# A change to a kernel

A Trainium2 kernel in Tile. Each change is traced through the code before it is run; then its result is given, and at the end why.

## The inputs

From the reference program:

~~~python
kernel_name = 'mk_gnn_resnorm_d1_gnn_r8_658456'
_drawn_inputs = setup_inputs
def setup_inputs(seed: int=0):
    np.random.seed(seed)
    _w = jnp.asarray
    def _rec_inputs():
        import jax
        import jax.numpy as jnp
        _gk = jax.random.key(seed)
        x = -0.0005121 + 1.001 * jax.random.normal(jax.random.fold_in(_gk, 1), (12500, 64), jnp.float32)
        src = jax.random.randint(jax.random.fold_in(_gk, 2), (400000,), 0, 12500, jnp.int32)
        dst = jnp.minimum((12500 * jax.random.uniform(jax.random.fold_in(_gk, 3), (400000,)) ** 2.0).astype(jnp.int32), 99999)
        _o = jnp.argsort(dst, stable=True)
        src = src[_o]
        dst = dst[_o]
        edge_attr_64 = -9.77346e-05 + 0.999888 * jax.random.normal(jax.random.fold_in(_gk, 12), (400000, 64), jnp.float32)
        return (x, src, dst, edge_attr_64)
    x, src, dst, edge_attr_64 = _rec_inputs()
    def _L0_gnn_setup():
        import jax, jax.numpy as jnp
        import numpy as np
        N_NODES = 6250
        N_EDGES = 100000
        NDIM_IN = 64
        EDIM = 64
        NDIM_OUT = 64
        key = jax.random.key(seed)
        ks = jax.random.split(key, 8)
        def xav(k, shape):
            fan_in, fan_out = (shape[0], shape[-1])
            std = np.sqrt(2.0) * np.sqrt(2.0 / (fan_in + fan_out))
            return jax.random.normal(k, shape, dtype=jnp.float32) * std
        return {'nfeats': jax.random.normal(ks[0], (N_NODES, NDIM_IN), dtype=jnp.float32), 'efeats': jax.random.normal(ks[1], (N_EDGES, EDIM), dtype=jnp.float32), 'W_ne': xav(ks[2], (NDIM_IN + EDIM, NDIM_OUT)), 'W_attn': xav(ks[3], (2 * NDIM_IN + EDIM, 1)), 'b_attn': jnp.zeros((1,), dtype=jnp.float32), 'W_out': xav(ks[4], (NDIM_IN + NDIM_OUT, NDIM_OUT)), 'src': jax.random.randint(ks[5], (N_EDGES,), 0, N_NODES, dtype=jnp.int64 if jax.config.jax_enable_x64 else jnp.int32), 'dst': jax.random.randint(ks[6], (N_EDGES,), 0, N_NODES, dtype=jnp.int64 if jax.config.jax_enable_x64 else jnp.int32)}
    _L0_gnn_all = _L0_gnn_setup()
    _L0_gnn_in = {k: v for k, v in _L0_gnn_all.items() if k in ('W_ne', 'W_attn', 'b_attn', 'W_out')}
    del _L0_gnn_all
    return {'x': x, 'src': src, 'dst': dst, 'edge_attr_64': edge_attr_64, 'L0_gnn_W_ne': _L0_gnn_in['W_ne'], 'L0_gnn_W_attn': _L0_gnn_in['W_attn'], 'L0_gnn_b_attn': _L0_gnn_in['b_attn'], 'L0_gnn_W_out': _L0_gnn_in['W_out']}
def setup_inputs(seed=0):
    import zlib
    import numpy as np
    out = dict(_drawn_inputs(seed))
    spreads = {}
    factors = {}
    for name, (base, spread) in spreads.items():
        noise = np.random.default_rng([zlib.crc32(name.encode()), seed]).standard_normal(out[name].shape)
        drawn = base * np.exp(spread * noise) if base else spread * noise
        out[name] = jnp.asarray(drawn.astype(out[name].dtype))
    for name, factor in factors.items():
        out[name] = (out[name] * factor).astype(out[name].dtype)
    return out
~~~

## The kernel

This version passes the check below. Parts that the changes do not touch are left out, as marked.

~~~python
from contextlib import ExitStack, nullcontext
import concourse.bass as bass
import concourse.tile as tile
from concourse import mybir
from concourse.bass import ds
from concourse.masks import make_identity
from concourse._compat import with_exitstack
F32 = mybir.dt.float32
I32 = mybir.dt.int32
AF = mybir.ActivationFunctionType
OP = mybir.AluOpType
AX = mybir.AxisListType
P = 128
T = 4
GE = P * T
# ... lines 16 to 21 left out
S = 48
BG = 32
BIG = 6
LOWS = 6
SG = 4
BS = 16
DO = BS + 1
HQ = 4
EW = 65
ZB = 8
ROUNDS = (12, 12, 12, 12, 12, 15, 13)
DB = len(ROUNDS)
EACHS = ((88, 3),)
EACH = EACHS[0][1]
CHUNKS = ((12, 2), (6, 5), (3, 11), (1, 1))
NODS = ((18, 2), (36, 3), (60, 4), (88, 5))
FIT = 5
ND = 16
HC = 8
NOD = NODS[-1][1]
DBL = 2
HB = 4
# ... lines 44 to 50 left out
def sorted_path(ctx, tc, x, dst, idx, edge, w_ne, w_attn, b_attn, w_out, out, flag):
    nc = tc.nc
    N, D = x.shape
    E = edge.shape[0]
    NB = (N + P - 1) // P
# ... lines 56 to 62 left out
    const = ctx.enter_context(tc.tile_pool(name="const", bufs=1))
    dram = ctx.enter_context(tc.tile_pool(name="dram", bufs=1, space=bass.MemoryType.DRAM))
# ... lines 65 to 68 left out
    ones_col = const.tile([P, 1], F32, name="ones_col")
# ... lines 70 to 72 left out
    DG = sum(ROUNDS)
    BD = max(ROUNDS)
# ... lines 75 to 85 left out
    NK = len(sizes)
# ... lines 87 to 89 left out
    def nodes_of(g):
        return next(n for upto, n in NODS if g < upto)
# ... lines 92 to 95 left out
    def kept_at(g):
        d = round_of(g)
        return g - begins[d] + d % 2 * BD
# ... lines 99 to 103 left out
    d3s = [const.tile([P, P + 2], I32, name=f"edges_of{i}") for i in range(2)]
# ... lines 105 to 118 left out
    table = dram.tile([NB * P, EW], F32, name="table")
    SD = (NB * P + 2 * S - 1) // S * S
    sdflat = dram.tile([SD], F32, name="sdflat")
    wins = [dram.tile([P, S], F32, name=f"wins{k}") for k in range((NG + P - 1) // P)]
    d0i = const.tile([1, NG], I32, name="d0i")
    lates = const.tile([P, NK], F32, name="lates")
    d0b = const.tile([P, NG], I16, name="d0b")
    fars = const.tile([P, NK + len(spans) + 1], F32, name="fars")
    nc.vector.memset(fars, 0.0)
    ups = const.tile([P, NK], F32, name="ups")
    earlies = const.tile([P, NK + 4], F32, name="earlies")
    nc.vector.memset(earlies, 0.0)
    both = const.tile([P, D], F32, name="both")
# ... lines 132 to 140 stand in the diff
    s_src = const.tile([P, NB], F32, name="s_src")
    low, place = (const.tile([P, T, DG], F32, name=n) for n in ("low", "place"))
    high, slot_ = (const.tile([P, T, DG], BF16, name=n) for n in ("high", "slot_"))
    y_dense = const.tile([P, T, 2 * BD], F32, name="y_dense")
    kept = const.tile([P, T, 2 * BD], F32, name="kept")
    outer = const.tile([1, 1], I32, name="outer")
    nc.vector.memset(outer, -1)
    accd = const.tile([P, DN + ND], F32, name="accd")
    nc.vector.memset(accd, 0.0)
    acce = const.tile([P, DN + NOD], F32, name="acce")
    nc.vector.memset(acce, 0.0)
    edge_both = const.tile([P, D], F32, name="edge_both")
    dn = const.tile([1, DG + 1], I32, name="dn")
    rel = const.tile([1, DG], I32, name="rel")
    counts = const.tile([P, NB, ND], F32, name="counts")
    own = const.tile([P, HC], F32, name="own")
    nc.vector.tensor_reduce(own, ident.rearrange("p (h n) -> p h n", n=ND), axis=AX.X, op=OP.add)
    node = const.tile([P, ND], F32, name="node")
    nc.vector.tensor_reduce(node, ident.rearrange("p (h n) -> p n h", n=ND), axis=AX.X, op=OP.add)
    meet = const.tile([1, 2], I32, name="meet")
# ... lines 161 to 164 left out
    feats = loop.enter_context(tc.tile_pool(name="feats", bufs=ZB))
    tiny = loop.enter_context(tc.tile_pool(name="tiny", bufs=2))
    psum = loop.enter_context(tc.tile_pool(name="psum", bufs=2, space=bass.MemoryType.PSUM))
    def cut(bank, *widths):
        at, out_ = 0, []
        for w in widths:
            out_.append(bank[:, at:at + w])
            at += w
        assert at <= 512
        return out_
    fixed = psum.tile([P, 512], F32, name="fixed", bufs=1)
    slots, w_edge, alpha, win, ysum, scrap = cut(fixed, S, D, T * BG, SG * S, SG * T, 8)
    w_edge = w_edge.unsqueeze(1)
    alpha0 = alpha
    alpha = alpha.rearrange("p (t g) -> p t g", t=T)
    win = win.rearrange("p (g s) -> p g s", g=SG)
    ysum = ysum.rearrange("p (g t) -> p g t", g=SG)
    soft = psum.tile([P, 512], F32, name="soft", bufs=1)
    yraw, ev, scan1, scan2 = cut(soft, T * BG, P, P, P)
    yraw = yraw.rearrange("p (t g) -> p t g", t=T)
    lines = psum.tile([P, 512], F32, name="lines", bufs=1)
    ends, ini, pp, w_src = cut(lines, 2 * P, 8, T * BS, D)
# ... lines 187 to 194 stand in the diff
        nc.sync.dma_start(out=srcs, in_=idx[0:DG].rearrange("g p c -> p g c"))
        return srcs
    def dense_places(srcs):
        ids = srcs[:, :, 0:T].rearrange("p g t -> p t g")
        for to, by, op in ((low, P - 1, OP.bitwise_and), (high, 7, OP.logical_shift_right)):
            parted = pre.tile([P, T, DG], I32, name="parted")
            nc.vector.tensor_scalar(parted, ids, by, None, op0=op)
            nc.scalar.activation(to, parted, AF.Copy)
        ends_ = pre.tile([P, T, DG], F32, name="ends_", bufs=1)
        nc.scalar.activation(ends_, srcs[:, :, T:2 * T].rearrange("p g t -> p t g"), AF.Copy)
        nc.vector.tensor_tensor(slot_, ends_, d0b[:, 0:DG].unsqueeze(1).to_broadcast([P, T, DG]), op=OP.subtract)
        for i, (a, b) in enumerate(spans):
            at, c, many = slice(a, b), slice(NK + i, NK + i + 1), nodes_of(a)
            to = slot_[:, :, at]
# ... lines 209 to 220 stand in the diff
        last = g0 + G == NG
        if last:
            nc.vector.memset(srcs, 0)
            nc.sync.dma_start(out=srcs[0:RP, G - 1], in_=idx[NG - 1, P - RP:P])
        for a in range(0, G - last, SG if k == 0 else G):
            b = min(a + (SG if k == 0 else G), G - last)
            nc.sync.dma_start(out=srcs[:, a:b], in_=idx[g0 + a:g0 + b].rearrange("g p c -> p g c"))
        return srcs
    def as_floats(k, srcs):
        G = sizes[k]
        nc.scalar.activation(pp[:, :, 0:G], srcs[:, 0:G, T:2 * T].rearrange("p g t -> p t g"), AF.Copy)
    def slots_of(k):
        g0, G = starts[k], sizes[k]
        drel = chunks.tile([P, T, BG], F32, name="drel", bufs=3)
        nc.vector.tensor_tensor(drel[:, :, 0:G], pp[:, :, 0:G],
                                d0b[:, g0:g0 + G].unsqueeze(1).to_broadcast([P, T, G]), op=OP.subtract)
# ... lines 237 to 239 left out
        nc.vector.tensor_reduce(fars[:, k:k + 1], drel[:, :, 0:G], axis=AX.XY, op=OP.max)
        nc.vector.tensor_scalar(fars[:, k:k + 1], fars[:, k:k + 1], 1.0 - widths[k], None, op0=OP.add)
        return drel
    def edges(g0, n):
        ze = feats.tile([P, SG, T, D], F32, name="ze", bufs=3)
# ... lines 245 to 252 left out
    def gather(g0, n, srcs, b0, plain):
        zx = feats.tile([P, SG, T, EW + D], F32, name="zx")
        for g in range(n):
            for t in range(T):
                r = RP if g0 + g == NG - 1 else P
                at = srcs[0:r, g0 + g - b0, t:t + 1]
# ... lines 259 to 277 left out
    def scores(g0, n, zx, drel, b0, plain):
# ... lines 279 to 284 left out
        pr = feats.tile([P, SG, T, D], F32, name="pr", bufs=1)
        nc.vector.tensor_tensor(pr[0:r, 0:n], ze[0:r, 0:n],
                                w_edge[0:r].unsqueeze(1).to_broadcast([r, n, T, D]), op=OP.mult)
        nc.vector.tensor_reduce(ysum[0:r, 0:n], pr[0:r, 0:n], axis=AX.X, op=OP.add)
        if plain:
            nc.vector.tensor_tensor(pr[:, 0:n], zx[:, 0:n, :, 1:EW],
                                    w_src.unsqueeze(1).unsqueeze(1).to_broadcast([P, n, T, D]), op=OP.mult)
            nc.vector.tensor_reduce(zx[:, 0:n, :, 0], pr[:, 0:n], axis=AX.X, op=OP.add)
        nc.vector.tensor_tensor(ysum[0:r, 0:n], ysum[0:r, 0:n], zx[0:r, 0:n, :, 0], op=OP.add)
        hot = work.tile([P, SG, T, S], BF16, name="hot", bufs=HB)[:, :, :, 0:Sk]
        nc.vector.tensor_tensor(
            hot[0:r, 0:n], slots[0:r, 0:Sk].unsqueeze(1).unsqueeze(1).to_broadcast([r, n, T, Sk]),
            drel[0:r, :, b:b + n].rearrange("p t g -> p g t").unsqueeze(3).to_broadcast([r, n, T, Sk]),
            op=OP.is_equal)
        at = pr[:, :, :, 0:Sk]
        nc.vector.tensor_tensor(at[0:r, 0:n], hot[0:r, 0:n],
                                win[0:r, 0:n, 0:Sk].unsqueeze(2).to_broadcast([r, n, T, Sk]), op=OP.mult)
        sdst = tiny.tile([P, SG, T], F32, name="sdst")
        nc.vector.tensor_reduce(sdst[0:r, 0:n], at[0:r, 0:n], axis=AX.X, op=OP.add)
        nc.vector.tensor_tensor(yraw[0:r, :, b:b + n].rearrange("p t g -> p g t"), ysum[0:r, 0:n], sdst[0:r, 0:n], op=OP.add)
        return hot
    def dense_edges(g0, n, name, by_group):
        to = work.tile([P, EACH * T, D], F32, name=name, bufs=1)
        of = edge[g0 * GE:(g0 + n) * GE, :]
        if by_group:
            to = to.rearrange("p (g t) f -> p g t f", t=T)
            nc.sync.dma_start(out=to[:, 0:n].rearrange("p g t f -> p g (t f)"),
                              in_=of.rearrange("(g p t) f -> p g (t f)", g=n, t=T))
        else:
            for g in range(n):
                at = (to[:, g // 2 * 2 * T:(g // 2 * 2 + 2) * T].rearrange("p (t g) f -> p t g f", g=2)[:, :, g % 2, :]
                      if g // 2 * 2 + 1 < n else to[:, g * T:(g + 1) * T])
                nc.sync.dma_start(out=at, in_=of[g * GE:(g + 1) * GE, :].rearrange("(p t) f -> p t f", t=T))
        return to
    def look_loads(g0, n):
        many = nodes_of(g0)
        wrow = tiny.tile([P, EACH, NOD], F32, name="wrow_d", bufs=1)[:, :, 0:many]
        nc.sync.dma_start(out=wrow[:, 0:n], in_=wins[0][g0:g0 + n, 0:many].unsqueeze(0).to_broadcast([P, n, many]))
        return dense_edges(g0, n, "ed", True), wrow
# ... lines 324 to 345 stand in the diff
        assert many == nodes_of(g0 + n - 1)
        pr = feats.tile([P, SG, T, D], F32, name="pr", bufs=1)
        total = tiny.tile([P, 2, EACH, T], F32, name="total")[:, :, 0:n]
        nc.vector.tensor_tensor(pr[:, 0:n], ed[:, 0:n], w_edge.unsqueeze(1).to_broadcast([P, n, T, D]), op=OP.mult)
        nc.vector.tensor_reduce(total[:, 0], pr[:, 0:n], axis=AX.X, op=OP.add)
        at = pr[:, 0].rearrange("p t f -> p (t f)")[:, 0:n * T * many].rearrange("p (g t n) -> p g t n", g=n, n=many)
        nc.vector.tensor_tensor(at, slots[:, 0:many].unsqueeze(1).unsqueeze(1).to_broadcast([P, n, T, many]),
                                slot_[:, :, g0:g0 + n].rearrange("p t g -> p g t").unsqueeze(3).to_broadcast([P, n, T, many]),
                                op=OP.is_equal)
        nc.vector.tensor_tensor(at, at, wrow[:, 0:n].unsqueeze(2).to_broadcast([P, n, T, many]), op=OP.mult)
# ... lines 356 to 371 stand in the diff
        for t in range(T):
            hi = big().rearrange("l p t -> l (p t)")[:, 0:wide]
            nc.scalar.activation(hi, places[:, 0:wide], AF.Square, bias=place[:, t, g:g + 1])
            nc.scalar.activation(hi, hi, AF.Relu, scale=-1.0, bias=1.0)
            lows.append(work.tile([P, P], F32, name="lows", bufs=LOWS))
            nc.vector.tensor_scalar(lows[t], count_, low[:, t, g:g + 1], kept[:, t, kept_at(g):kept_at(g) + 1],
                                    op0=OP.is_equal, op1=OP.mult)
            highs.append(hi)
# ... lines 380 to 392 stand in the diff
            rel[0:1, g:g + 1], engines=(EngineType.DVE,), min_val=0, max_val=ND - nodes_of(g),
            skip_runtime_bounds_check_because=within)
# ... lines 395 to 403 stand in the diff
        w = w.rearrange("p (t g n) -> p t g n", t=T, n=many)
        for j in range(n):
            nc.vector.tensor_tensor(w[:, :, j], slots[:, 0:many].unsqueeze(1).to_broadcast([P, T, many]),
                                    slot_[:, :, g0 + j:g0 + j + 1].to_broadcast([P, T, many]), op=OP.is_equal)
            nc.vector.tensor_tensor(w[:, :, j], w[:, :, j],
                                    kept[:, :, kept_at(g0 + j):kept_at(g0 + j) + 1].to_broadcast([P, T, many]), op=OP.mult)
        return w
    def node_of(g):
        _, vs = nc.values_load_multi_w_load_instructions(
# ... lines 413 to 421 stand in the diff
            if h + 1 < n:
                steps = [(of[:, t * 2 * D:(t + 1) * 2 * D], w[:, t, h:h + 2]) for t in range(T)]
            else:
                steps = [(of[:, t * D:(t + 2) * D], w[:, t:t + 2, h]) for t in range(0, T, 2)]
            for i, (rows_, cols) in enumerate(steps):
                nc.tensor.matmul(z[:, h:h + 2], rows_, cols, start=(i == 0), stop=(i + 1 == len(steps)), skip_group_check=True)
        return g0, n, z
    def edge_sum(g0, n, z):
        for c in range(n + n % 2):
            of = slice(c % 2 * D, (c % 2 + 1) * D)
            at = acce[of, ds(node_of(g0 + min(c, n - 1)), nodes_of(g0))]
            nc.vector.tensor_tensor(at, at, z[of, c, :], op=OP.add)
    def node_products(g0):
        pairs = psum.tile([P, SG, P], F32, name="pg", bufs=4).rearrange("p a b -> p (a b)")
        for h0 in range(0, NB, HC):
            m = min(HC, NB - h0)
            nc.tensor.matmul(pairs[0:m * ND, 0:m * D], counts[:, h0:h0 + m, :].rearrange("l h n -> l (h n)"),
                             xall[:, h0:h0 + m, 1:EW], start=(h0 == 0), stop=(h0 + m == NB), skip_group_check=True)
        return g0, pairs
    def node_pick(g0, pairs):
        pr = feats.tile([P, SG, T, D], F32, name="pr", bufs=1)
        mine = pr[:, 0:2].rearrange("p g t f -> p (g t) f")
        nc.vector.tensor_tensor(mine, pairs.rearrange("p (h f) -> p h f", f=D),
                                own.unsqueeze(2).to_broadcast([P, HC, D]), op=OP.mult)
        sums_ = work.tile([P, D], F32, name="sums_", bufs=1)
        nc.vector.tensor_reduce(sums_, mine.rearrange("p h f -> p f h"), axis=AX.X, op=OP.add)
# ... lines 448 to 456 stand in the diff
        nc.vector.tensor_tensor(at, at, z, op=OP.add)
    def in_order(row):
        return row.rearrange("o (g h) -> o h g", h=HQ)
    def to_line(line, col):
        nc.tensor.transpose(in_order(line), col, ident)
    def to_col(col, line):
        nc.tensor.transpose(col, line, ident[0:1, 0:1])
    def turned(table_):
        line = tiny.tile([1, 2, P], F32, name="line", bufs=1)
        nc.scalar.activation(line.rearrange("o k (h g) -> o k h g", h=HQ),
                             table_[:, :, 0:P].rearrange("o k (g h) -> o k h g", h=HQ), AF.Copy)
        for i in range(2):
            to_col(ini[:, i:i + 1], line[:, i, :])
    def neighbours(k, d=None):
        g0, G = starts[k], sizes[k]
# ... lines 472 to 476 left out
        rows_ = [(0, g0, n)] if d is None else [(0, g0, n), (DO, begins[d], ROUNDS[d])]
        for to, g0, n in rows_:
            for h in range(HQ):
                r0 = 0
                if g0 == 0 and h == 0:
                    nc.sync.dma_start(out=d3[to:to + 1, 0:1], in_=outer)
                    nc.sync.dma_start(out=d3[to:to + 1, 1:P + 2], in_=dst[0:P + 1].unsqueeze(0))
                    r0 = 1
                if n > r0:
                    at = dst[(g0 + r0) * GE + h * P - 1:(g0 + r0) * GE + h * P]
                    nc.sync.dma_start(out=d3[h * BG + to + r0:h * BG + to + n, :],
                                      in_=bass.AP(at.tensor, at.offset, [[GE, n - r0], [1, P + 2]]))
        if last:
            nc.sync.dma_start(out=d3[G - 1:G, 0:P + 1], in_=dst[E - P - 1:E].unsqueeze(0))
# ... lines 491 to 493 left out
        nc.scalar.activation(far, d3, AF.Copy, scale=FAR)
# ... lines 495 to 498 left out
        same = rows.tile([P, P + 1], F32, name="same", bufs=2)
        nc.scalar.activation(same, step, AF.Relu, bias=1.0)
# ... lines 501 to 504 left out
        nc.scalar.activation(mask, pen, AF.Relu, bias=1.0)
# ... lines 506 to 509 left out
    def lines_of(step, same, pen, mask):
        rw = tiny.tile([1, 4, P], F32, name="rw", bufs=1)
        nc.scalar.activation(rw[:, 0:2, :], pens, AF.Copy)
        nc.scalar.activation(rw[:, 2:4, :], pens, AF.Relu, bias=1.0)
        return step, same, pen, mask, rw
    def softmax(k, about, carry, d=None, carry_d=None):
# ... lines 516 to 522 left out
        step, same, pen, mask = about[0:4]
# ... lines 524 to 645 left out
    def products(k, pg, zx, w, groups, r=P):
# ... lines 647 to 655 left out
    def add_in(g0, n, pg, b0, fac):
        Sk = widths[starts.index(b0)]
        _, vs = nc.values_load_multi_w_load_instructions(
# ... lines 659 to 667 left out
    before = ExitStack()
    pre = before.enter_context(tc.tile_pool(name="pre", bufs=2))
# ... lines 670 to 690 left out
    ids = pre.tile([DG, P, 2 * T], I32, name="ids", bufs=1)
# ... lines 692 to 702 left out
    with before:
# ... lines 704 to 720 left out
        with tc.manual_schedule(engines={EngineType.DVE, EngineType.Pool, EngineType.Activation, EngineType.PE, EngineType.SP}):
# ... lines 722 to 740 left out
            d0f = pre.tile([1, NG], F32, name="d0f", bufs=1)
            nc.vector.tensor_copy(d0f, d0i)
            for g0 in range(0, NG, 3 * P):
                n = min(3 * P, NG - g0)
                pb = psum.tile([P, SG, P], F32, name="pg", bufs=4).rearrange("p k n -> p (k n)")
                nc.tensor.matmul(pb[:, :n], ones_row, d0f[:, g0:g0 + n], start=True, stop=True)
                nc.scalar.activation(d0b[:, g0:g0 + n], pb[:, :n], AF.Copy)
            nc.vector.tensor_scalar(dn, d0f[:, 0:DG + 1], float(DN - 1), None, op0=OP.min)
            relf = pre.tile([1, DG], F32, name="relf", bufs=1)
            at = 0
            for n, many in CHUNKS:
                chunked = [a.rearrange("o (c g) -> o c g", g=n) for a in (relf[:, at:at + n * many], d0f[:, at:at + n * many])]
                nc.vector.tensor_tensor(chunked[0], chunked[1], chunked[1][:, :, 0:1].to_broadcast([1, many, n]), op=OP.subtract)
                at += n * many
            room = pre.tile([1, DG], F32, name="room", bufs=1)
            for a, b in spans:
                nc.vector.memset(room[:, a:b], float(ND - nodes_of(a)))
            over_ = pre.tile([1, DG], F32, name="over_", bufs=1)
            nc.vector.tensor_tensor(over_, relf, room, op=OP.subtract)
            nc.vector.tensor_reduce(fars[0:1, NK + len(spans):NK + len(spans) + 1], over_, axis=AX.X, op=OP.max)
# ... lines 761 to 764 left out
            ahead += [gather(g0, n, lists[0], DG, True) for g0, n in lots0[2:]]
            for k in range(1, NW):
                window(k)
            nc.scalar.activation(s_src, xall[:, :, 0], AF.Copy)
            nc.scalar.activation(count_, places[:, 0:P], AF.Copy)
            parted_row = pre.tile([DG, P, T], I32, name="parted_row", bufs=1)
            nc.vector.tensor_scalar(parted_row, ids[:, :, 0:T], P - 1, None, op0=OP.bitwise_and)
# ... lines 772 to 777 stand in the diff
            for c, (a, b) in enumerate(((starts[1], DG), (DG, begins[-2]))):
                nc.vector.tensor_tensor(earlies[:, NK + c:NK + c + 1], d0b[:, a:a + 1], d0b[:, b:b + 1], op=OP.subtract)
                nc.vector.tensor_scalar(earlies[:, NK + c:NK + c + 1], earlies[:, NK + c:NK + c + 1], -0.5, None, op0=OP.add)
            nc.vector.tensor_scalar(earlies[:, NK + 2:NK + 3], d0b[:, DG:DG + 1], -1.0, float(DN - 1), op0=OP.mult, op1=OP.add)
        last_of_front = nc.vector.memset(scrap_row, 0.0).ins
    work = loop.enter_context(tc.tile_pool(name="work", bufs=2))
    rows = loop.enter_context(tc.tile_pool(name="rows", bufs=1))
    with tc.issue_after(last_of_front):
        nc.vector.memset(acc, 0.0)
    pwt = psum.tile([P, SG, P], F32, name="pg", bufs=4)
# ... lines 788 to 790 left out
    wt = work.tile([P, NBC // 2, P], F32, name="xtt", bufs=2)[0:D]
# ... lines 792 to 797 left out
    def late_of(k):
        nc.vector.tensor_scalar(lates[:, k:k + 1], d0b[:, starts[k] + sizes[k] - 1:starts[k] + sizes[k]],
                                float(S - RING - zeroed[-1] * P), None, op0=OP.add)
    def raised():
        worst = tiny.tile([P, 4], F32, name="worst")
        bad = tiny.tile([P, 4], F32, name="bad")
        for i, (col, op) in enumerate(((fars, OP.max), (ups, OP.max), (lates, OP.max), (earlies, OP.min))):
            nc.vector.tensor_reduce(worst[:, i:i + 1], col, axis=AX.X, op=op)
        nc.vector.tensor_scalar(bad[:, 0:3], worst[:, 0:3], 0.0, None, op0=OP.is_gt)
        nc.vector.tensor_scalar(bad[:, 3:4], worst[:, 3:4], 0.0, None, op0=OP.is_lt)
        pbad = psum.tile([P, SG, P], F32, name="pg", bufs=4)[0:1, 0, 0:4]
        nc.tensor.matmul(pbad, ones_col, bad, start=True, stop=True)
        some = tiny.tile([1, 1], F32, name="some")
        nc.vector.tensor_reduce(some, pbad, axis=AX.X, op=OP.max)
        nc.vector.tensor_scalar(some, some, 1.0, None, op0=OP.min)
# ... lines 813 to 831 left out
    def x_part(c0, xtt, po, opens):
        for j in range(0, size_of(c0), 2):
            nc.tensor.matmul(po[:, j:j + 2, :], xtt[:, j // 2, :], twice, start=opens and j == 0, stop=False,
                             skip_group_check=True)
# ... lines 836 to 843 left out
    def behind_front(c0, po):
        unwrap(c0)
        for j in range(size_of(c0)):
            nc.tensor.matmul(po[:, j, :], sums_of(c0, j), both, start=False, stop=True,
                             skip_group_check=True)
        return c0, po
    def finish2(c0, xtt):
# ... lines 851 to 854 left out
        for j in range(n):
            nc.tensor.matmul(po[:, j, :], sums_of(c0, j), both, start=False, stop=bool(c0), skip_group_check=True)
            if not c0:
                nc.tensor.matmul(po[:, j, :], acce[:, j * P:(j + 1) * P], edge_both, start=False, stop=True,
                                 skip_group_check=True)
# ... lines 860 to 875 left out
        nc.vector.tensor_reduce(mean, po, axis=AX.X, op=OP.add)
        nc.vector.scalar_tensor_tensor(po, mean.unsqueeze(2).to_broadcast([P, n, D]), -1.0 / D, po, op0=OP.mult, op1=OP.add)
        sq = feats.tile([P, SG, T, D], F32, name="pr", bufs=1)[:, 0]
# ... lines 879 to 881 left out
        nc.scalar.activation(var, var, AF.Sqrt, scale=1.0 / D, bias=eps_col)
# ... lines 883 to 901 left out
    with loop:
# ... lines 903 to 919 left out
        def some_products():
            if later:
                k, g0, n, zx, w, b0, fac, g, pg = later[0]
                pg = bank(k) if pg is None else pg
                upto = min(n, g + SG // 2)
                products(k, pg, zx, w, range(g, upto))
                later[0][7:] = [upto, pg]
                if upto == n:
                    later.pop(0)
                    behind.append((g0, n, pg, b0, fac))
        looks, counting, open_counts = list(range(DG)), [], []
        seen, dense_carry, resolved_at, at_rest = [], None, None, []
        joined = None
        loads = rows_again = None
        def alike(todo):
# ... lines 935 to 937 left out
            return [todo.pop(0) for _ in range(n)]
        def drawn(steps, between_):
# ... lines 940 to 942 left out
            try:
                next(steps)
                assert False
            except StopIteration as end:
                return end.value
        with tc.manual_schedule(engines={EngineType.PE, EngineType.DVE, EngineType.Activation, EngineType.SP}):
            ready, turns = {}, []
            resting, batch_looks, batch_counts = None, [], []
            for k in range(2):
                as_floats(k, lists[k])
                ready[k] = slots_of(k)
            about = between(0)
            at_ends(*about)
# ... lines 956 to 962 stand in the diff
                srcs, drel = lists.pop(k), ready.pop(k)
                more = k + 2 < len(sizes)
                if more:
                    lists[k + 2] = listed(k + 2)
                if k:
                    joined = resting
                    batch_looks = alike(looks)
                    batch_counts = alike(counting)
                    if batch_looks and batch_looks[-1] + 1 in begins:
                        at_rest.append(round_of(batch_looks[-1]))
                    resting = at_rest.pop(0) if at_rest and joined is None and len(alike(list(counting))) == len(counting) else None
                    assert resting is None or resting + 1 < DB or cleaned[-1] >= 2 * NBC
                if k + 1 < len(sizes):
                    neighbours(k + 1, resting)
                tiles = [ahead.pop(0) if ahead else gather(g0, n, srcs, b0, k == 0) for g0, n in lots[k]]
                parts = []
                after = None
# ... lines 980 to 989 stand in the diff
                            m = min(P, NG - j * P)
                            nc.sync.dma_start(out=wins[j][0:m, :], in_=wks[j][0:m])
                    hot = scores(g0, n, tiles[i], drel, b0, k == 0)
# ... lines 993 to 1002 stand in the diff
                    if k and i < min(2, len(batch_looks)):
                        turns.append(look_turn(rows_ahead.pop(0)))
# ... lines 1005 to 1011 stand in the diff
                        look_rows(batch_looks[0], len(batch_looks), loads)
                    if k and i == 1 and batch_counts:
                        open_counts.append(dense_counts(batch_counts[0]))
                    if i == 3 and batch_counts:
                        rows_again = dense_edges(batch_counts[0], len(batch_counts), "ep", False)
                    if open_ and i == (0 if final or chunk_of is not None else 1):
# ... lines 1018 to 1024 stand in the diff
                            nc.vector.tensor_scalar(earlies[:, k:k + 1], d0b[:, starts[k + 1]:starts[k + 1] + 1],
                                                    -float((due[k][-1] + size_of(due[k][-1])) * P), None, op0=OP.add)
                    if i == (0 if final else 1):
                        if more:
                            as_floats(k + 2, lists[k + 2])
                        if k + 1 < len(sizes):
                            after = between(k + 1)
                    if resolved_at is not None and not looks and not counting and not batch_counts and k >= resolved_at + 1:
                        if i == 1 and block0 is None:
                            block0 = finish0(0)
                        elif i == 2 and block0:
                            block0 = finish2(*finish1(*block0))
                        elif i == 3 and block0:
                            finish3(*block0)
                            block0 = ()
                    if final and i == 1:
                        assert block0 == ()
                        late_of(k)
                        raised()
                        fronts = [front(*ready_x, pps[:, 0:NBC * D].rearrange("p (j d) -> p j d", d=D), True)]
                        c0 = ready_x[0] + NBC
                        assert NB - NBC // 2 <= c0 < NB
                        x1 = finish1(*finish0(c0))
                        fronts.append(front(*x1, pps[:, 3 * P:512].rearrange("p (j d) -> p j d", d=D), False))
                node_z = None
                def dense_step(n):
                    nonlocal opened, summed, resolved_at, node_z
                    if n == 0 and opened:
                        opened = node_pick(*opened)
# ... lines 1054 to 1061 stand in the diff
                    if n > 1 and behind:
                        sums.append(behind.pop(0))
# ... lines 1064 to 1071 stand in the diff
                            resolved_at = k
                        opened = node_z = None
                    if n + 1 < len(batch_looks):
                        if n:
# ... lines 1076 to 1082 stand in the diff
                fac, joint, carry, carry_d = drawn(softmax(k, about, carry, joined, dense_carry if joined is not None else None), dense_step)
                if fac_d is not None and k > fac_at[1]:
                    at = node_of(fac_at[0])
                    for a1 in (accd[:, ds(at, 1)], acce[:, ds(at, 1)]):
                        nc.vector.tensor_scalar(a1, a1, fac_d, None, op0=OP.mult)
                    fac_d = None
                if joined is not None:
                    d, dense_carry = joined, carry_d
                    nc.scalar.activation(kept[:, :, kept_at(begins[d]):kept_at(begins[d]) + ROUNDS[d]], alpha[:, :, DO:DO + ROUNDS[d]], AF.Copy)
                    if joint is not None:
                        assert fac_d is None
                        fac_d = tiny.tile([P, 1], F32, name="fac_c", bufs=1)
                        nc.scalar.activation(fac_d, joint, AF.Copy)
                        fac_at = (begins[d], k)
                    counting.extend(range(begins[d], begins[d + 1]))
                while later:
                    some_products()
# ... lines 1100 to 1105 stand in the diff
                if final:
                    for i, (g0, n, zx, w) in enumerate(lasts):
                        pg = bank(k)
                        products(k, pg, zx, w, range(n), rows_of(g0, n))
                        sums.append((g0, n, pg, b0, fac if i == 0 else None))
                    break
                add_up()
                edges_of = chunk_of = None
                if batch_counts:
                    edges_of = (batch_counts[0], len(batch_counts), rows_again,
                                dense_weights(batch_counts[0], len(batch_counts)))
                    if batch_counts[-1] + 1 in chunk_ends:
                        chunk_of = batch_counts[-1] + 1 - chunk_ends[batch_counts[-1] + 1]
                if after:
                    about = after
                    at_ends(*about)
                if done and ready_x:
                    assert done.pop(0) == ready_x[0]
# ... lines 1124 to 1127 left out
                for i, (g0, n, zx, hot) in enumerate(parts):
                    w = weights(g0, n, hot, b0)
                    if i == 0:
                        while open_counts:
                            dense_sum(*open_counts.pop(0))
                    if i < NOW:
                        pg = bank(k)
                        products(k, pg, zx, w, range(n))
                        sums.append((g0, n, pg, b0, fac if i == 0 else None))
                    else:
                        later.append([k, g0, n, zx, w, b0, None, 0, None])
# ... lines 1139 to 1146 left out
def general_path(ctx, tc, x, dst, idx, edge, w_ne, w_attn, b_attn, w_out, out):
    nc = tc.nc
    N, D = x.shape
    E = edge.shape[0]
    NB = (N + P - 1) // P
# ... lines 1152 to 1157 left out
    const = ctx.enter_context(tc.tile_pool(name="const", bufs=1))
    dram = ctx.enter_context(tc.tile_pool(name="dram", bufs=1, space=bass.MemoryType.DRAM))
# ... lines 1160 to 1191 left out
    with tc.tile_pool(name="pre", bufs=2) as pre:
# ... lines 1193 to 1219 left out
    with tc.tile_pool(name="rng", bufs=1) as rng, \
            tc.tile_pool(name="rngp", bufs=1, space=bass.MemoryType.PSUM) as rngp:
# ... lines 1222 to 1236 left out
        for op, to in ((OP.min, gmin), (OP.max, gmax)):
# ... lines 1238 to 1245 left out
        hi = rng.tile([P, 1], F32, name="hi")
        nc.vector.tensor_scalar(lo, part, float(P), None, op0=OP.mult)
# ... lines 1248 to 1253 left out
        nc.vector.tensor_scalar(met, pmin, hi, None, op0=OP.is_le)
# ... lines 1255 to 1260 left out
        nc.vector.tensor_reduce(last, mark, axis=AX.XY, op=OP.max)
        nc.vector.tensor_scalar(gno, gno, -1.0, float(NG + 1), op0=OP.mult, op1=OP.add)
        nc.vector.tensor_tensor(mark, met, gno, op=OP.mult)
        nc.vector.tensor_reduce(nfirst, mark, axis=AX.XY, op=OP.max)
# ... lines 1265 to 1288 left out
    work = ctx.enter_context(tc.tile_pool(name="work", bufs=2))
    tiny = ctx.enter_context(tc.tile_pool(name="tiny", bufs=4))
# ... lines 1291 to 1326 left out
        nc.scalar.activation(pen, pd, AF.Abs, bias=negslot, scale=FAR)
# ... lines 1328 to 1330 left out
        nc.vector.tensor_reduce(s, prod, axis=AX.X, op=OP.add)
# ... lines 1332 to 1336 left out
    def maxima(b, pd, pen, psc):
# ... lines 1338 to 1348 left out
        bias = tiny.tile([P, 3], F32, name="bias")
        nc.vector.tensor_scalar(bias, sb, top, None, op0=OP.subtract)
        nc.vector.tensor_copy(sb[:, 2:3], top)
        nc.scalar.activation(pd, m, AF.Exp, bias=bias[:, 0:1])
        low = work.tile([P, T, P], F32, name="low")
        nc.scalar.activation(low, m, AF.Exp, bias=bias[:, 1:2], scale=SLOPE)
# ... lines 1355 to 1374 left out
    with tc.tile_pool(name="psum", bufs=2, space=bass.MemoryType.PSUM) as psum:
# ... lines 1376 to 1381 left out
        with tc.For_i(0, n_items, U):
            nc.vector.tensor_scalar(kk, kk, float(U), None, op0=OP.add)
            entries(psum, ent_next)
            with tc.manual_schedule():
                ahead = scores(psum, 0)
                weighed = summed = None
                for i in range(U):
# ... lines 1389 to 1393 left out
                    if summed is not None:
                        add(*summed)
                        summed = None
                    wt = weights(psum, pd, low)
                    if weighed is not None:
                        summed = sums(psum, *weighed)
# ... lines 1400 to 1403 left out
    with tc.tile_pool(name="fin", bufs=2) as fin, \
            tc.tile_pool(name="finp", bufs=2, space=bass.MemoryType.PSUM) as finp:
# ... lines 1406 to 1490 left out
        held = np.full(full * GE - (n - GE), -1, dst.dtype)
        last = np.concatenate([held, dst[full * GE:]])
        parts.append(np.concatenate([src[n - GE:].reshape(1, P, T), last.reshape(1, P, T)], axis=2))
    return np.ascontiguousarray(np.concatenate(parts, axis=0))
def kernel(x, src, dst, edge_attr_64, L0_gnn_W_ne, L0_gnn_W_attn, L0_gnn_b_attn, L0_gnn_W_out):
# ... lines 1496 to 1511 left out
    for name, a in arrays.items():
        a = np.ascontiguousarray(a)
        maps[f"in_{name}_dram"] = a
        args.append(nc.dram_tensor(f"in_{name}_dram", a.shape, mybir.dt.from_np(a.dtype),
                                   kind="ExternalInput").ap())
    args.append(nc.dram_tensor("out_0_dram", arrays["x"].shape, F32, kind="ExternalOutput").ap())
# ... lines 1518 to 1521 left out
~~~

## The check

Each version is built for the chip and then run in the instruction-level simulator with its race detector on. The run must end, and the outputs must be finite and agree with the reference within bounds. A version can fail by a data race, a semaphore race, a deadlock, NaN or inf, wrong values, a read of memory that it has not written, or a refusal by the build. The simulator fills memory that was never written with NaN and refuses most reads of bytes that still belong to an earlier tile. Tile gives a tile its slot at its first write; tiles of one tag take their slots in the order in which the code first writes them, while other ready work may be reordered; a deadlock over slots is found when the kernel is built.

## Change 1, to the kernel above

~~~diff
--- before.py
+++ after.py
@@ -132,9 +132,13 @@
     twice = const.tile([P, P], F32, name="twice")
     nc.vector.memset(twice, 0.0)
     low_rows = dram.tile([DG, P, T], BF16, name="low_rows")
+    high_rows = dram.tile([DG, P, T], BF16, name="high_rows")
+    found_rows = dram.tile([DG, P * T], F32, name="found_rows")
     p_col = const.tile([P, 1], F32, name="p_col")
     nc.gpsimd.iota(p_col, pattern=[[0, 1]], base=0, channel_multiplier=-1,
                    allow_small_or_imprecise_dtypes=True)
+    h_col = const.tile([P, 1], F32, name="h_col")
+    nc.scalar.activation(h_col, p_col, AF.Copy, scale=-1.0)
     places = const.tile([P, NB * NOD], I16, name="places")
     nc.gpsimd.iota(places, pattern=[[1, NB * NOD]], base=0, channel_multiplier=0,
                    allow_small_or_imprecise_dtypes=True)
@@ -187,8 +191,9 @@
     pp = pp.rearrange("p (t g) -> p t g", t=T)
     ends = ends[0:1].rearrange("o (k i) -> o k i", k=2)
     pps = psum.tile([P, 512], F32, name="pps", bufs=1)
-    pens, sixth, count_ = cut(pps, 2 * P, P, P)
-    sixth, w_dst = sixth[:, 0:NB], sixth[:, 0:D]
+    pens, zs, count_ = cut(pps, 2 * P, P, P)
+    w_dst = zs[:, 0:D]
+    assert NOD <= FIT and (EACH + EACH % 2) * NOD <= D
     pens = pens[0:1].rearrange("o (k i) -> o k i", k=2)
     def dense_list():
         srcs = pre.tile([P, DG, 2 * T], I32, name="dense_srcs", bufs=1)
@@ -209,12 +214,6 @@
             nc.vector.tensor_reduce(fars[:, c], to, axis=AX.XY, op=OP.max)
             nc.vector.tensor_scalar(fars[:, c], fars[:, c], 1.0 - many, None, op0=OP.add)
             nc.vector.scalar_tensor_tensor(place[:, :, at], high[:, :, at], -float(min(FIT, many)), to, op0=OP.mult, op1=OP.subtract)
-            if many > FIT:
-                assert many == FIT + 1
-                lift = pre.tile([P, T, b - a], F32, name="lift", bufs=1)
-                nc.vector.tensor_scalar(lift, high[:, :, at], float(FIT - 1), float(FIT - NB * FIT), op0=OP.mult, op1=OP.add)
-                nc.vector.scalar_tensor_tensor(lift, to, float(FIT), lift, op0=OP.is_ge, op1=OP.mult)
-                nc.vector.tensor_tensor(place[:, :, at], place[:, :, at], lift, op=OP.add)
     def listed(k):
         g0, G = starts[k], sizes[k]
         srcs = chunks.tile([P, BS, 2 * T], I32, name="srcs", bufs=3)
@@ -324,22 +323,43 @@
     def look_row(g):
         row = work.tile([P, P * T], BF16, name="low_of", bufs=1)
         nc.sync.dma_start(out=row, in_=low_rows[g:g + 1].rearrange("g p t -> g (p t)").to_broadcast([P, P * T]))
-        return row
+        row2 = work.tile([P, P * T], BF16, name="high_of", bufs=2)[0:NB]
+        nc.sync.dma_start(out=row2, in_=high_rows[g:g + 1].rearrange("g p t -> g (p t)").to_broadcast([NB, P * T]))
+        return row, row2
     def big():
         return work.tile([P, P, T], F32, name="big", bufs=BIG)
-    def look_turn(row):
+    def look_turn(rows_):
+        row, row2 = rows_
         hot = big()
         flat_ = hot.rearrange("l p t -> l (p t)")
         nc.scalar.activation(flat_, row, AF.Square, bias=p_col)
         nc.scalar.activation(flat_, flat_, AF.Relu, scale=-1.0, bias=1.0)
-        return hot
+        return flat_, row2
     def spare():
         return psum.tile([P, SG, P], F32, name="pg", bufs=4).rearrange("p a b -> p (a b)")
-    def look_products(hot, bank_):
-        found = bank_[:, 0:T * NB].rearrange("p (t h) -> p t h", t=T)
-        for t in range(T):
-            nc.tensor.matmul(found[:, t, :], hot[:, :, t], s_src, start=True, stop=True)
-        return found
+    def look_products(turn):
+        hot, row2 = turn
+        bank_ = spare()
+        nc.tensor.matmul(bank_[0:NB], s_src, hot, start=True, stop=True)
+        return bank_, row2
+    def look_hits(g, found):
+        bank_, row2 = found
+        hits = big().rearrange("l p t -> l (p t)")[0:NB]
+        nc.vector.scalar_tensor_tensor(hits, row2, h_col[0:NB], bank_[0:NB], op0=OP.is_equal, op1=OP.mult)
+        return g, bank_, hits
+    def look_sum(g, bank_, hits):
+        nc.tensor.matmul(bank_[0:1], ones_col[0:NB], hits, start=True, stop=True)
+        line = work.tile([1, P * T], F32, name="found", bufs=1)
+        nc.scalar.activation(line, bank_[0:1], AF.Copy)
+        nc.scalar.dma_start(out=found_rows[g:g + 1], in_=line)
+    def look_back(g0, n):
+        cols = tiny.tile([P, EACH, T], F32, name="cols", bufs=1)[:, 0:n]
+        nc.sync.dma_start(out=cols, in_=found_rows[g0:g0 + n].rearrange("g (p t) -> p g t", t=T))
+        return g0, n, cols
+    def look_scores(g0, n, cols):
+        y0 = kept_at(g0)
+        y = y_dense[:, :, y0:y0 + n].rearrange("p t g -> p g t")
+        nc.vector.tensor_tensor(y, y, cols, op=OP.add)
     def look_rows(g0, n, loads):
         ed, wrow = loads
         many = nodes_of(g0)
@@ -356,16 +376,6 @@
         nc.vector.tensor_reduce(total[:, 1], at, axis=AX.X, op=OP.add)
         y0 = kept_at(g0)
         nc.vector.tensor_tensor(y_dense[:, :, y0:y0 + n].rearrange("p t g -> p g t"), total[:, 0], total[:, 1], op=OP.add)
-    def look_scores(g, found):
-        pr = feats.tile([P, SG, T, D], F32, name="pr", bufs=1)
-        hits = pr.rearrange("p g t f -> p (g t f)")[:, 0:T * NB].rearrange("p (t h) -> p t h", t=T)
-        nc.vector.tensor_tensor(hits, count_[:, 0:NB].unsqueeze(1).to_broadcast([P, T, NB]),
-                                high[:, :, g:g + 1].to_broadcast([P, T, NB]), op=OP.is_equal)
-        nc.vector.tensor_tensor(hits, hits, found, op=OP.mult)
-        picked = tiny.tile([P, T], F32, name="picked")
-        nc.vector.tensor_reduce(picked, hits, axis=AX.X, op=OP.add)
-        y = y_dense[:, :, kept_at(g)]
-        nc.vector.tensor_tensor(y, y, picked, op=OP.add)
     def dense_counts(g):
         highs, lows = [], []
         wide = NB * min(FIT, nodes_of(g))
@@ -380,13 +390,6 @@
         to = psum.tile([P, SG, P], F32, name="pg", bufs=4).rearrange("p a b -> p (a b)")[:, 0:wide]
         for t in range(T):
             nc.tensor.matmul(to, lows[t], highs[t], start=(t == 0), stop=(t == T - 1))
-        if nodes_of(g) > FIT:
-            hi = big().rearrange("l p t -> l (p t)")[:, 0:T * NB].rearrange("l (t h) -> l t h", t=T)
-            for t in range(T):
-                nc.scalar.activation(hi[:, t], places[:, wide:wide + NB], AF.Square, bias=place[:, t, g:g + 1])
-            nc.scalar.activation(hi, hi, AF.Relu, scale=-1.0, bias=1.0)
-            for t in range(T):
-                nc.tensor.matmul(sixth, lows[t], hi[:, t], start=(t == 0), stop=(t == T - 1), skip_group_check=True)
         return g, to
     def dense_sum(g, to):
         _, vs = nc.values_load_multi_w_load_instructions(
@@ -395,9 +398,6 @@
         n = min(FIT, nodes_of(g))
         at = counts[:, :, ds(vs[0], n)]
         nc.vector.tensor_tensor(at, at, to.rearrange("p (h n) -> p h n", n=n), op=OP.add)
-        if nodes_of(g) > FIT:
-            at = counts[:, :, ds(vs[0] + FIT, 1)]
-            nc.vector.tensor_tensor(at, at, sixth.unsqueeze(2), op=OP.add)
     def dense_weights(g0, n):
         many = nodes_of(g0)
         w = tiny.tile([P, T * EACH * NOD], F32, name="wd", bufs=1)[:, 0:T * EACH * many]
@@ -413,9 +413,9 @@
             dn[0:1, g:g + 1], engines=(EngineType.DVE,), min_val=0, max_val=DN - 1,
             skip_runtime_bounds_check_because=within)
         return vs[0]
-    def edge_products(g0, n, ep, w, bank_):
+    def edge_products(g0, n, ep, w):
         many = nodes_of(g0)
-        z = bank_[:, T * NB:T * NB + (n + n % 2) * many].rearrange("p (g n) -> p g n", n=many)
+        z = zs[:, 0:(n + n % 2) * many].rearrange("p (g n) -> p g n", n=many)
         flat_ = ep.rearrange("p a f -> p (a f)")
         for h in range(0, n, 2):
             of = flat_[:, h * T * D:min(h + 2, EACH) * T * D]
@@ -448,9 +448,9 @@
         if g0 + chunk_sizes[-1] < DG:
             nc.vector.memset(counts, 0.0)
         return g0, sums_
-    def node_turn(g0, sums_, bank_):
-        z = bank_[0:D, 512 - ND:512]
-        nc.tensor.matmul(z, sums_, node, start=True, stop=True)
+    def node_turn(g0, sums_):
+        z = zs[0:D, D:D + ND]
+        nc.tensor.matmul(z, sums_, node, start=True, stop=True, skip_group_check=True)
         return g0, z
     def node_sum(g0, z):
         at = accd[0:D, ds(node_of(g0), ND)]
@@ -772,6 +772,11 @@
             low_row = pre.tile([DG, P, T], BF16, name="low_row", bufs=1)
             nc.scalar.activation(low_row, parted_row, AF.Copy)
             nc.sync.dma_start(out=low_rows, in_=low_row)
+            parted_row = pre.tile([DG, P, T], I32, name="parted_row", bufs=1)
+            nc.vector.tensor_scalar(parted_row, ids[:, :, 0:T], 7, None, op0=OP.logical_shift_right)
+            high_row = pre.tile([DG, P, T], BF16, name="high_row", bufs=1)
+            nc.scalar.activation(high_row, parted_row, AF.Copy)
+            nc.sync.dma_start(out=high_rows, in_=high_row)
             dense_places(dense_list())
             nc.vector.tensor_copy(of_next[:, 2:4], meet)
             nc.vector.tensor_tensor(of_next[:, 2:3], of_next[:, 2:3], of_next[:, 3:4], op=OP.is_equal)
@@ -956,7 +961,7 @@
             nc.scalar.dma_start(out=wins[0], in_=wks[0])
             ahead_of(*flat[0])
             turned_x, ready_x, open_ = finish0(DBL), None, None
-            block0 = edges_of = chunk_of = opened = fac_d = summed = shared = None
+            block0 = edges_of = chunk_of = opened = fac_d = summed = looked = back = None
             for k, G in enumerate(sizes):
                 b0 = starts[k]
                 final = k + 1 == len(sizes)
@@ -980,10 +985,15 @@
                 for i, (g0, n) in enumerate(lots[k]):
                     if g0 in follows:
                         ahead_of(*follows[g0])
+                    if looked and i == 0:
+                        back, looked = look_back(*looked), None
                     if k and i == 0 and batch_looks:
                         loads = look_loads(batch_looks[0], len(batch_looks))
                         rows_ahead = [look_row(batch_looks[0])]
-                    if joined is not None and i == 0:
+                    if back and i == 1:
+                        look_scores(*back)
+                        back = None
+                    if joined is not None and i == 1:
                         nc.scalar.activation(yraw[:, :, DO:DO + ROUNDS[joined]], y_dense[:, :, kept_at(begins[joined]):kept_at(begins[joined]) + ROUNDS[joined]], AF.Copy)
                     if k == 0 and i == len(lots[k]) - 1:
                         for j in range(1, NW):
@@ -993,10 +1003,9 @@
                     if i == 0:
                         if chunk_of is not None:
                             opened = node_products(chunk_of)
-                        if edges_of or batch_looks or chunk_of is not None:
-                            shared = spare()
+                        about = lines_of(*about)
                         if edges_of:
-                            summed = edge_products(*edges_of, shared)
+                            summed = edge_products(*edges_of)
                     parts.append((g0, n, tiles[i], hot))
                     if k and i == 1 and (batch_looks or batch_counts or joined is not None):
                         add_up()
@@ -1005,7 +1014,7 @@
                         if i + 1 < len(batch_looks):
                             rows_ahead.append(look_row(batch_looks[i + 1]))
                     if k and i == 1 and batch_looks:
-                        seen.append((batch_looks[0], look_products(turns.pop(0), shared)))
+                        seen.append((batch_looks[0], look_products(turns.pop(0))))
                     if k == 1 and i == 1:
                         nc.vector.memset(counts, 0.0)
                     if k and i == 2 and batch_looks:
@@ -1018,7 +1027,6 @@
                         finish3(*open_)
                         open_ = None
                     if i == 0:
-                        about = lines_of(*about)
                         if turned_x:
                             ready_x, turned_x = finish1(*turned_x), None
                         if due[k] and not final:
@@ -1054,8 +1062,7 @@
                     if n == 0 and summed:
                         edge_sum(*summed)
                         summed = None
-                    if seen:
-                        look_scores(*seen.pop(0))
+                    hits = look_hits(*seen.pop(0)) if seen else None
                     if n in (0, 3):
                         while open_counts:
                             dense_sum(*open_counts.pop(0))
@@ -1064,8 +1071,10 @@
                     add_up(1)
                     for _ in range(2 if n == 0 else 1):
                         some_products()
+                    if hits:
+                        look_sum(*hits)
                     if n == 0 and opened:
-                        node_z = node_turn(*opened, shared)
+                        node_z = node_turn(*opened)
                     if n == 1 and node_z:
                         node_sum(*node_z)
                         if node_z[0] + chunk_sizes[-1] == DG:
@@ -1076,7 +1085,7 @@
                             turns.append(look_turn(rows_ahead.pop(0)))
                             if n + 2 < len(batch_looks):
                                 rows_ahead.append(look_row(batch_looks[n + 2]))
-                        seen.append((batch_looks[n + 1], look_products(turns.pop(0), spare())))
+                        seen.append((batch_looks[n + 1], look_products(turns.pop(0))))
                     if n > 1:
                         for g in batch_counts[1:2] if n == 2 else batch_counts[2:]:
                             open_counts.append(dense_counts(g))
@@ -1100,6 +1109,7 @@
                 if final:
                     nc.scalar.activation(scrap_row[:, 0:1], ones_row[:, 0:1], AF.Sqrt)
                     lasts = [(g0, n, zx, weights(g0, n, hot, b0)) for g0, n, zx, hot in parts]
+                looked = (batch_looks[0], len(batch_looks)) if batch_looks else None
                 assert not seen and (not final or not open_counts)
                 sums.extend(behind)
                 behind.clear()
~~~

### Trace

1. Hunks in order.
 - Constants: DRAM `high_rows`, `found_rows`; SBUF `h_col` [128,1].
 - PSUM `pps`: columns 256:384 become `zs`; `sixth` goes.
 - `dense_places`: the `many > FIT` branch goes.
 - Look helpers: `look_row` adds tag `high_of` (bufs=2); `look_products` takes its own `pg` bank; new `look_hits`, `look_sum` (tag `found`, bufs=1), `look_back` (tag `cols`), `look_scores`.
 - `dense_counts`, `dense_sum`: sixth-node branches go.
 - `edge_products`, `node_turn`: outputs move to `zs`.
 - Front: a second `parted_row`, `high_row`, one DMA.
 - Main loop: `looked`/`back` carry a batch to the next k; the `yraw` copy moves to i == 1; `lines_of` moves ahead of `edge_products`; `dense_step` splits hits and sum.

2. Shapes. `NOD` = 5 and `EACH` = 3, so the assert reads 5 <= 5 and 4*5 = 20 <= 64. No group has `many > FIT`, so the removed branches never ran. `zs` is 128 wide: edge z takes 0:20, node z takes 64:80, `w_dst` 0:64. `pps` sums to 256+128+128 = 512.

3. Look arithmetic. NB = 98. `nc.tensor.matmul(bank_[0:NB], s_src, hot, ...)` has lhsT [128,98] and rhs [128,512], giving [98,512], one 2 KiB bank. Column e = p*4+t holds `s_src[low_e, h]` on partition h. `h_col` is -(-p) = p; -0 equals 0 under `is_equal`. `row2` is bf16 below 98, exact. `look_hits` has one PSUM tensor input (`bank_`), one SBUF tensor and a pointer scalar: the Trainium skill's PSUM page allows VectorE one PSUM tensor input. The ones matmul [98,1] x [98,512] gives [1,512], in the same p*4+t order that `look_back` splits. Values agree with the old sum.

4. Do `high_rows` and `h_col` have writers? `nc.sync.dma_start(out=high_rows, in_=high_row)` is in the front, before any `look_row` (k >= 1). The second `parted_row` reuses one slot; its predecessor's reader, the `low_row` activation, is earlier in code. `h_col` follows the iota of `p_col`. Closed by those lines.

5. Is `pps` safe as an accumulator? Each pair in `edge_products` runs four (or two) matmuls back to back under a manual PE order, with start only at i == 0. `pens` is read by `lines_of(*about)` before them. A `first_mm` clears bits and not data, so `count_` and finished columns survive. `node_turn` runs at n == 0 after `edge_sum` is issued, in other columns. At final i == 1, `front` writes `pps` from column 0; `assert block0 == ()` demands that `resolved_at` was set and block 0 finished, hence the last edge and node sums were already taken. No loss there.

6. Order of `y_dense`. `look_rows` writes at i == 2 of k; `look_scores` adds at i == 1 of k+1; the `yraw` copy for `joined` now follows it at i == 1. With the last batch of a round at k, `joined` is at k+1 earliest. This holds.

7. `pg` and `big`. In a k with `pairs`, the live `pg` banks from `add_up()` at i == 1 to n == 0 are look, `pairs`, counts: three of four. `node_pick` and `dense_sum` free two before `some_products` needs one. `big`: two hots plus four highs is six, and hot 0 is consumed by `look_products` before `dense_counts`. `hits` finds a slot.

8. `high_of`, bufs=2, batch of three (`EACH` = 3), k >= 1. Trip i=0: row2 of look 0, slot 0, then after `look_turn` row2 of look 1, slot 1. Trip i=1: `turns.append(look_turn(rows_ahead.pop(0)))`, then `rows_ahead.append(look_row(batch_looks[i + 1]))` requests look 2. Its `low_of` DMA waits only for `look_turn(1)` on ScalarE. Its `high_of` DMA needs slot 0, whose last reader is `look_hits` of look 0. That is called only in `dense_step(0)`: `hits = look_hits(*seen.pop(0)) if seen else None`, after all four lots' scores on VectorE.

9. What does that hold up? SP is in the manual schedule's engine set, so its queue keeps code order; from i = 1 it stands at the `nc.sync.dma_start(out=row2, ...)`. Before the change look 2 waited only for ScalarE. Anything that SP must load for `scores` at i = 2 or 3, issued after this point, closes a cycle: VectorE `scores` waits for the load, the load waits behind row2, row2 waits for `look_hits`, and `look_hits` is behind `scores` on VectorE.

10. Are there such loads? The printed SP lines after i == 1 are `dense_edges(..., "ep", False)` at i == 3, used next k, and no cycle follows from it. `look_rows` uses loads issued at i == 0. But each lot begins with `if g0 in follows: ahead_of(*follows[g0])`, primed once by `ahead_of(*flat[0])`. One prime means one lot ahead: at i = 2 it fetches for lot 3, after the blocked row2. `ze` has only 3 slots for 4 lots, so lot 3's edge tile cannot be loaded before lot 0's scores either. The bodies of `ahead_of`, `edges` and the head of `scores` are left out, so the queue is not printed; every printed bulk load of edge or window rows (`dense_edges`, `look_loads`) is on `nc.sync`.

11. Remaining places. `look_back` on SP at k+1 waits for the `found_rows` DMAs of the previous dense steps, all issued earlier on ScalarE. `found` bufs=1 makes ScalarE wait for its own earlier DMA, which needs nothing later. `assert not seen` holds: looks 0, 1, 2 are popped at n = 0, 1, 2. Growth in `work` is about 4 KiB (2 KiB `high_of`, 2 KiB `found`); the total cannot be formed.

12. Forecast. Arithmetic, PSUM layout and the carry over k close. The weak place is the third `high_of` tile: it blocks SP from i = 1 to `dense_step(0)`. If the per-lot fetch for lot 3 is on SP, as the printed pattern suggests, the cycle is certain on every schedule and found at build. Should that fetch use another queue or run two lots ahead, the version would pass. Deadlock is held somewhat likelier.

Verdict before the run: it deadlocks (chance of passing: 42 in 100).

### Result

The version deadlocked.

~~~text
DeadlockException: Deadlock detected!
Tile high_of_1111 (needed by I-1112, InstDMACopy from kernel.py::327) is waiting for a slot of tag 'high_of' (without tag= or offset=, a tile's tag is its name) of pool 'work' (bufs=2); all of that tag's slots are held by high_of_1040, high_of_1062.
Tile zx_1460 (needed by I-1463, InstDMACopy from kernel.py::258) is waiting for a slot of tag 'zx' (without tag= or offset=, a tile's tag is its name) of pool 'feats' (bufs=8); all of that tag's slots are held by zx_1362, zx_1411, zx_424, zx_473, zx_834, zx_883, zx_932, zx_981.
If the tiles on a line above must be live at the same time, raise bufs= for their tag or give some of them another tag.
  line 1528, in kernel: with tile.TileContext(nc) as tc:
~~~

## Trying a fix

Steps 8 to 10 found this fault. `high_of_1111`, the third `high_of` tile of a batch, waits for a slot while `high_of_1040` and `high_of_1062` hold both; only `look_hits` in `dense_step` frees one. The `zx_1460` line, with its eight held slots, is likely the same stall seen from the gathers.

~~~diff
--- before.py
+++ after.py
@@ -324,5 +324,5 @@
         row = work.tile([P, P * T], BF16, name="low_of", bufs=1)
         nc.sync.dma_start(out=row, in_=low_rows[g:g + 1].rearrange("g p t -> g (p t)").to_broadcast([P, P * T]))
-        row2 = work.tile([P, P * T], BF16, name="high_of", bufs=2)[0:NB]
+        row2 = work.tile([P, P * T], BF16, name="high_of", bufs=EACH)[0:NB]
         nc.sync.dma_start(out=row2, in_=high_rows[g:g + 1].rearrange("g p t -> g (p t)").to_broadcast([NB, P * T]))
         return row, row2
~~~

A batch has at most `EACH` = 3 looks, so no `high_of` load inside a batch waits for `look_hits`. Looks 0, 1 and 2 are read at n = 0, 1 and 2, before the next batch needs their slots, so SP moves on. The third slot costs 512 * 2 bytes = 1 KiB per partition; the total cannot be formed and may overflow. `zx`, `big` and `pg` show no cycle of their own, but a hidden one is possible. Chance of passing: 77 in 100.

The patched version passed the check.

The passing run confirms that the third `high_of` slot removes the stall, and that no second fault or overflow of space was hidden; it was not run on a chip. It does not show which load closed the cycle. The patch cures the fault and keeps the whole change, for 1 KiB more per partition. Another place to mend would be the `row2` load, issued after `look_hits` of look 0. That the `zx` line is the same stall was an inference over left-out lines.

## Why change 1 failed

The deciding rule, from the check's description and the message: a tile waits at its first write until a slot of its tag is released, and a queue kept in code order waits with it. Before the change `look_row` loaded only `low_of`, and the load for look 2 at i == 1 waited only for `look_turn` of look 1, on ScalarE in the same trip. So no load inside a batch waited for the `dense_step` calls that follow the four lots.

On a chip. The build stops while the instructions are being ordered, so no program exists and nothing reaches a chip.

The trace in hindsight. Step 8 decided it, with the slot count and the late reader, and step 9 carried it to SP. Step 10 rested on left-out lines: that the late lot's load is issued on `nc.sync` behind `row2` was inferred from the printed loads. The results settle that a cycle existed and that the third `high_of` slot breaks it, not which load closed it. The trace did not foresee that `zx` would also stall. The patched version bears out the trace's view that arithmetic, PSUM layout and the carry over k hold.

To carry over. When a helper that loads ahead in an ordered schedule gains a second tile, compare the tag's `bufs` with the loads issued before that tile's own last reader, and not with the release of the older tile loaded beside it. Fewer slots than such loads is a deadlock only where that last reader in turn needs the waiting load itself or something queued behind it; otherwise it is only a wait.
